# A change to a kernel

A Trainium2 kernel in raw Bass. Each change is traced through the code before it is run; then its result is given, and at the end why.

## The inputs

From the reference program:

~~~python
kernel_name = 'mk_seq_postln_d1_jaxref_r4_b56138'
_drawn_inputs = setup_inputs
def setup_inputs(seed: int=0):
    np.random.seed(seed)
    _w = jnp.asarray
    def _L0_attn_setup():
        import jax, jax.numpy as jnp
        import numpy as np
        import math
        D_MODEL = 512
        NUM_HEADS = 16
        HEAD_DIM = D_MODEL // NUM_HEADS
        key = jax.random.key(seed)
        k_x, k_wqkv, k_bqkv, k_wo, k_bo = jax.random.split(key, 5)
        B, S = (2, 512)
        scale = 1.0 / math.sqrt(D_MODEL)
        return {'x': jax.random.normal(k_x, (B, S, D_MODEL), dtype=jnp.float32), 'w_qkv': jax.random.normal(k_wqkv, (3 * D_MODEL, D_MODEL), dtype=jnp.float32) * scale, 'b_qkv': jax.random.normal(k_bqkv, (3 * D_MODEL,), dtype=jnp.float32) * 0.01, 'w_out': jax.random.normal(k_wo, (D_MODEL, D_MODEL), dtype=jnp.float32) * scale, 'b_out': jax.random.normal(k_bo, (D_MODEL,), dtype=jnp.float32) * 0.01}
    _L0_attn_in = _L0_attn_setup()
    def _L0_ffn_setup():
        import jax, jax.numpy as jnp
        import numpy as np
        ZERO_POINT = 128.0
        def _dequant(wq, scale):
            return (wq.astype(jnp.float32) - ZERO_POINT) * scale[:, None]
        key = jax.random.key(seed)
        ks = jax.random.split(key, 7)
        H, I = (512, 2048)
        B, S = (2, 512)
        hidden_state = jax.random.normal(ks[0], (B, S, H), dtype=jnp.float32)
        gate_w = jax.random.randint(ks[1], (I, H), 0, 64, dtype=jnp.int32)
        up_w = jax.random.randint(ks[2], (I, H), 0, 64, dtype=jnp.int32)
        down_w = jax.random.randint(ks[3], (H, I), 0, 64, dtype=jnp.int32)
        gate_scale = jax.random.uniform(ks[4], (I,), dtype=jnp.float32) * 0.02
        up_scale = jax.random.uniform(ks[5], (I,), dtype=jnp.float32) * 0.02
        down_scale = jax.random.uniform(ks[6], (H,), dtype=jnp.float32) * 0.02
        return {'hidden_state': hidden_state, 'gate_w': gate_w, 'gate_scale': gate_scale, 'up_w': up_w, 'up_scale': up_scale, 'down_w': down_w, 'down_scale': down_scale}
    _L0_ffn_in = _L0_ffn_setup()
    _d = {'L0_attn_x': _L0_attn_in['x'], 'L0_attn_w_qkv': _L0_attn_in['w_qkv'], 'L0_attn_b_qkv': _L0_attn_in['b_qkv'], 'L0_attn_w_out': _L0_attn_in['w_out'], 'L0_attn_b_out': _L0_attn_in['b_out'], 'L0_ffn_gate_w': _L0_ffn_in['gate_w'], 'L0_ffn_gate_scale': _L0_ffn_in['gate_scale'], 'L0_ffn_up_w': _L0_ffn_in['up_w'], 'L0_ffn_up_scale': _L0_ffn_in['up_scale'], 'L0_ffn_down_w': _L0_ffn_in['down_w'], 'L0_ffn_down_scale': _L0_ffn_in['down_scale']}
    _x0 = _d['L0_attn_x']
    _d['L0_attn_x'] = jax.random.normal(jax.random.fold_in(jax.random.key(seed), 1), (4, 512, 512), dtype=_x0.dtype)
    del _x0
    return _d
def setup_inputs(seed=0):
    import zlib
    import numpy as np
    out = dict(_drawn_inputs(seed))
    spreads = {}
    factors = {}
    for name, (base, spread) in spreads.items():
        noise = np.random.default_rng([zlib.crc32(name.encode()), seed]).standard_normal(out[name].shape)
        drawn = base * np.exp(spread * noise) if base else spread * noise
        out[name] = jnp.asarray(drawn.astype(out[name].dtype))
    for name, factor in factors.items():
        out[name] = (out[name] * factor).astype(out[name].dtype)
    return out
~~~

## The kernel

This version passes the check below. Parts that the changes do not touch are left out, as marked.

~~~python
# ... lines 1 to 6 stand in the diff
    ALU, ACT = mybir.AluOpType, mybir.ActivationFunctionType
    P = 128
    B, S, D = x.shape
    HD = 32
    H = D // HD
    I = gate_w.shape[0]
    ND = D // P
    NT = S // P
    NI = I // P
    HG = P // HD
    NG = H // HG
# ... lines 18 to 24 stand in the diff
    ZERO_POINT = 128.0
    FLOOR = -3.0e38
    TPR = 4
    NROUND = (NE + D) // (P * TPR)
    STACK = 3 * HD
# ... lines 30 to 59 stand in the diff
    out_v = out.rearrange("b (t p) d -> b p t d", p=P)
    gate_v = gate_w.rearrange("(i p) d -> i p d", p=P)
    up_v = up_w.rearrange("(i p) d -> i p d", p=P)
    down_v = down_w.rearrange("(t p) (r c) -> r t p c", p=P, c=TPR * P)
    FIRST_PIECES = [("g", 0), ("u", 0)] + [("d", 0, t) for t in range(ND)]
# ... lines 65 to 68 left out
    WEIGHTS = [p for p in PIECES if p[0] != "y"]
    INTS = 8
    SHIFTS = 4
    TURNS = list(range(9)) + [("y", 0)] + list(range(9, 12)) + [("y", 2)] + list(range(12, NI))
    def of_batch(view, b):
        return view[bass.ds(b, 1)].rearrange("o p t d -> (o p) t d")
    ctx = ExitStack()
    with ctx:
        def sb(name, shape, dt=F32, where=ctx):
            return where.enter_context(nc.sbuf_tensor(name, shape, dt))
        def sem(name):
            return ctx.enter_context(nc.semaphore(name))
# ... lines 81 to 86 left out
        z_tok = sb("z_tok", [P, NT, D])
# ... lines 88 to 92 left out
        att = ExitStack()
        q_stack = [sb(f"q_stack{i}", [STACK, HG, S], F32R, att) for i in range(2)]
        k_stack = [sb(f"k_stack{i}", [STACK, HG, S], F32R, att) for i in range(2)]
        wT_hi = sb("wT_hi", [P, ND, NE + D], F32R, att)
        wT_lo = sb("wT_lo", [P, ND, NE + D], F32R, att)
        q_hi = sb("q_hi", [P, S], F32R, att)
        q_lo = sb("q_lo", [P, S], F32R, att)
        k_hi = sb("k_hi", [P, S], F32R, att)
        k_lo = sb("k_lo", [P, S], F32R, att)
        v_tok = sb("v_tok", [P, NT, D], F32, att)
        attT_hi = sb("attT_hi", [P, NG, S], F32R, att)
        attT_lo = sb("attT_lo", [P, NG, S], F32R, att)
        causal = sb("causal", [P, S], F32, att)
        row_max = sb("row_max", [P, NT, HG], F32, att)
        neg_max = sb("neg_max", [P, NT, HG], F32, att)
        row_sum = sb("row_sum", [P, NT, HG], F32, att)
        inv_sum = sb("inv_sum", [P, NT, HG], F32, att)
        inv_wide = sb("inv_wide", [P, 2, NT, HG, HD], F32, att)
        invT = sb("invT", [P, S], F32, att)
        attT = sb("attT", [P, 2, S], F32, att)
        bias_qk = sb("bias_qk", [P, 2 * NG], F32, att)
        bias_v = sb("bias_v", [P, D], F32, att)
        bias_o = sb("bias_o", [P, D], F32, att)
        P_WIDTH = [(qb + 1) * P for qb in range(NT)]
        P_FIRST = [HG * sum(P_WIDTH[:qb]) for qb in range(NT)]
        probs_sb = sb("probs_sb", [P, HG * sum(P_WIDTH)], F32, att)
        probs = [probs_sb[:, P_FIRST[qb]:P_FIRST[qb] + HG * P_WIDTH[qb]].rearrange("p (j k) -> p j k", j=HG)
                 for qb in range(NT)]
        probsT = sb("probsT", [P, 4, HG, P], F32, att)
        w_stage = [t.rearrange("p (s d) -> p s d", s=TPR) for t in
                   (probs_sb[:, 0:TPR * D], probs_sb[:, TPR * D:2 * TPR * D],
                    probsT.rearrange("p n j q -> p (n j q)"))] + [z_tok[:, :, :]]
        att.close()
        ffn = ExitStack()
        w_int = sb("w_int", [P, INTS, D], I32, ffn)
        w_shift = sb("w_shift", [P, SHIFTS, D], F32, ffn)
        d_scale = sb("d_scale", [P, D], F32, ffn)
# ... lines 130 to 141 left out
        bank = [ctx.enter_context(nc.psum_tensor(f"bank{i}", [P, 512], F32)) for i in range(8)]
        pj, score, pT, pv_acc = bank[0:2], bank[2:4], bank[4:6], bank[6:8]
# ... lines 144 to 154 left out
        z_loaded = sem("z_loaded")
        res_ready = sem("res_ready")
        pj_full = sem_pair("pj_full")
        pj_drained = sem_pair("pj_drained")
# ... lines 159 to 164 left out
        exp_done = sem("exp_done")
        inv_done = sem("inv_done")
        inv_widened = sem("inv_widened")
# ... lines 168 to 172 left out
        att_ready = sem("att_ready")
        z_done = sem("z_done")
        stat_done = sem("stat_done")
        mv_done = sem("mv_done")
        var_done = sem("var_done")
        rstd_done = sem("rstd_done")
        y1_done = sem("y1_done")
        y1_stored = sem("y1_stored")
# ... lines 181 to 206 left out
        def wait_alone(eng, sem, value):
            value = eng.to_reg(value) if not isinstance(value, int) else value
            eng.wait_ge(consts_ready, 1)
            eng.wait_ge(sem, value)
        def turns_of(ahead):
            return TURNS if ahead else list(range(NI))
        def piece_place(piece):
            kind, n = piece[:2]
# ... lines 215 to 236 left out
        def _(sp):
            def load_w(r):
                src = w_qkv[r * TPR * P:(r + 1) * TPR * P, :] if r < NE // (TPR * P) else w_out
                sp.dma_start(w_stage[r], src.rearrange("(s p) d -> p s d", p=P)).then_inc(w_loaded[r], 16)
            for r in range(2):
                load_w(r)
            sp.dma_start(x_tok[:, :, :], x_v[0]).then_inc(x_loaded, 16)
            for r in range(2, NROUND):
                load_w(r)
            with nc.allow_non_contiguous_dma(reason="a bias per partition"):
                for j in range(HG):
                    sp.dma_start(bias_qk[j:P:HG, :],
                                 b_qkv[0:2 * D].rearrange("(c j d) -> j d c", j=HG, d=HD)[j]).then_inc(bias_loaded, 16)
            sp.dma_start(bias_v[:, :], b_qkv[2 * D:3 * D].partition_broadcast(P)).then_inc(bias_loaded, 16)
            sp.dma_start(bias_o[:, :], b_out.partition_broadcast(P)).then_inc(bias_loaded, 16)
            sp.wait_ge(w_full, NROUND * TPR)
            sp.dma_start(z_tok[:, :, :], x_v[0]).then_inc(z_loaded, 16)
            def stack(jobs, b, r):
                wait_alone(sp, pj_drained[jobs.bank("k", r)], jobs.done("k", r))
                if r >= 2:
                    wait_alone(sp, score_full, b * (UNITS * HG) + (r - 1) * (NT * HG))
                for n, (qs, ks) in enumerate(((q_hi, k_hi), (q_hi, k_lo), (q_lo, k_hi))):
                    to = slice(HD * n, HD * (n + 1))
                    sp.dma_start(q_stack[r % 2][to, :, :].bitcast(F32), qs[:, :].bitcast(F32)).then_inc(stacked, 16)
                    sp.dma_start(k_stack[r % 2][to, :, :].bitcast(F32), ks[:, :].bitcast(F32)).then_inc(stacked, 16)
            stack(front_jobs, 0, 0)
            stack(front_jobs, 0, 1)
            def store_y1(b):
                for t in range(NT):
# ... lines 266 to 284 stand in the diff
            batch(B - 1, False, False)
            def load_piece(m):
                kind, n = WEIGHTS[m][:2]
                if m >= INTS:
                    sp.wait_ge(fw_shifted, m - INTS + 1)
                src = gate_v[n] if kind == "g" else up_v[n] if kind == "u" else down_v[n, WEIGHTS[m][2]]
                sp.dma_start(w_int[:, m % INTS, :], src).then_inc(fw_loaded[m % INTS], 16)
            sp.wait_ge(score_full, B * UNITS * HG)
            for m in range(INTS):
                load_piece(m)
            with nc.allow_non_contiguous_dma(reason="a scale per partition"):
# ... lines 296 to 302 stand in the diff
            store_y1(B - 1)
            sp.wait_ge(y1_stored, 16 * B * NT)
            sp.dma_start(z_tok[:, :, :], y1_v[0]).then_inc(r_loaded, 16)
            for m in range(INTS, len(WEIGHTS)):
                load_piece(m)
            def store_out(b):
                for t in range(NT):
                    wait_alone(sp, out_done, b * NT + t + 1)
                    sp.dma_start(of_batch(out_v, b)[:, t, :], z_tok[:, t, :]).then_inc(out_stored, 16)
            def ffn_batch(b, ahead):
                if ahead:
                    wait_alone(sp, yT_kept, b * ND)
                    sp.dma_start(x_tok[:, :, :], of_batch(y1_v, b + 1)).then_inc(y_loaded, 16)
                store_out(b - 1)
                wait_alone(sp, out_stored, b * (16 * NT))
                sp.dma_start(z_tok[:, :, :], of_batch(y1_v, b)).then_inc(r_loaded, 16)
# ... lines 319 to 322 left out
            sp.wait_ge(out_stored, 16 * B * NT)
        @block.gpsimd
        def _(pool):
# ... lines 326 to 335 left out
                pool.wait_ge(var, b + 1)
                nc.gpsimd.tensor_tensor(ln_rstd[:, :], ln_var[:, :], half_power[:, :], ALU.pow).then_inc(rstd, 1)
            def batch(b, first):
                for u in range(UNITS):
                    g, qb = divmod(u, NT)
                    wait_alone(pool, inv_done, b * UNITS + u + 1)
                    nc.gpsimd.tensor_copy(inv_wide[:, g % 2, qb, :, :],
# ... lines 343 to 349 stand in the diff
                        last.then_inc(res_ready, 1)
            batch(0, True)
            with pool.Fori(1, B) as b:
                batch(b, False)
            root(B - 1, var_done, rstd_done)
            with pool.Fori(0, B) as b:
                root(b, var2_done, rstd2_done)
        @block.scalar
        def _(act):
            act.wait_ge(consts_ready, 1)
            nc.scalar.activation(ln_rstd[:, :], half_power[:, :], ACT.Exp).then_inc(pT_evicted[0], 1)
            with act.Fori(0, NROUND // 2) as r:
                for s in range(TPR):
                    act.wait_ge(w_full, r * TPR + s + 1)
                    nc.scalar.activation(by_row(wT_hi, r * (TPR * P) + s * P),
                                         w_bank[s][:, :].rearrange("p (c j d) -> p c j d", c=ND, j=HG),
                                         ACT.Copy).then_inc(w_hi_done, 1)
            act.wait_ge(bias_loaded, 16 * (HG + 2))
            def x_hi(jobs, c):
                act.wait_ge(pj_full[jobs.bank("x", c)], jobs.done("x", c))
                nc.scalar.activation(xT_hi[:, c, :], pj[jobs.bank("x", c)][:, :], ACT.Copy).then_inc(x_hi_done, 1)
            def qk_hi(jobs, b, kind, r):
                n = "qk".index(kind)
                act.wait_ge(pj_full[jobs.bank(kind, r)], jobs.done(kind, r))
                if r >= 1:
                    act.wait_ge(stacked, (b * NG + r) * STACK_DMAS)
                chunk = n * NG + r % NG
                nc.scalar.activation((q_hi, k_hi)[n][:, :], pj[jobs.bank(kind, r)][:, :], ACT.Identity,
                                     bias=bias_qk[:, chunk:chunk + 1]).then_inc(qk_hi_done, 1)
            def exponentials(b, u, j):
                act.wait_ge(neg_done, b * UNITS + u + 1)
                qb = u % NT
                nc.scalar.activation(probs[qb][:, j, :], probs[qb][:, j, :], ACT.Exp, bias=neg_max[:, qb, j:j + 1],
                                     scale=SCALE, accum_out=row_sum[:, qb, j:j + 1]).then_inc(exp_done, 1)
            def att_hi(b, g):
                act.wait_ge(att_done, b * NG + g + 3)
                nc.scalar.activation(attT_hi[:, g, :], attT[:, g % 2, :], ACT.Copy).then_inc(att_hi_done, 1)
            for c in range(ND):
                x_hi(front_jobs, c)
            for r in range(2):
                if r == 1:
                    with act.Fori(NROUND // 2, NROUND) as r2:
                        for s in range(TPR):
                            act.wait_ge(w_full, r2 * TPR + s + 1)
                            nc.scalar.activation(wT_hi[:, :, bass.ds(r2 * (TPR * P) + s * P, P)],
                                                 w_bank[s][:, :].rearrange("p (c e) -> p c e", c=ND),
                                                 ACT.Copy).then_inc(w_hi_done, 1)
                for kind in "qk":
                    qk_hi(front_jobs, 0, kind, r)
# ... lines 399 to 414 stand in the diff
                        if j < HG // 2 and (ahead or u + 1 < UNITS):
                            exponentials(b, u + 1, 2 * j)
                            exponentials(b, u + 1, 2 * j + 1)
                        if g > 0 and s == 2:
                            att_hi(b, g - 1)
# ... lines 420 to 428 stand in the diff
                                     ACT.Copy).then_inc(piece_evicted(PIECES[n])[0], 1)
            def gate_out(b, i, bank):
                act.wait_ge(gate_full, b * NI + i + 1)
                nc.scalar.activation(silu[:, i % 2, :], bank[:, :], ACT.Silu,
# ... lines 433 to 436 left out
            def y_hi(b):
                act.wait_ge(up_full, (b + 1) * NI)
                for c in range(ND):
                    act.wait_ge(yT_kept, b * ND + c + 1)
# ... lines 441 to 453 left out
            def ffn_batch(b, ahead):
                turns = turns_of(ahead)
                for n, i in enumerate(turns):
                    if isinstance(i, tuple):
                        for c in (i[1], i[1] + 1):
                            act.wait_ge(yT_full, (b - 1) * ND + c + 1)
# ... lines 460 to 470 left out
        def _(dve):
# ... lines 472 to 474 left out
            with dve.Fori(0, NROUND // 2) as r:
                for s in range(TPR):
                    first = r * (TPR * P) + s * P
                    dve.wait_ge(w_hi_done, r * TPR + s + 1)
                    nc.vector.tensor_tensor(by_row(wT_lo, first),
                                            w_bank[s][:, :].rearrange("p (c j d) -> p c j d", c=ND, j=HG),
                                            by_row(wT_hi, first).bitcast(F32), ALU.subtract).then_inc(w_free, 1)
            dve.wait_ge(bias_loaded, 16 * (HG + 2))
            dve.wait_ge(consts_ready, 1)
            def x_lo(jobs, count, c):
                dve.wait_ge(x_hi_done, count + c + 1)
                nc.vector.tensor_tensor(xT_lo[:, c, :], pj[jobs.bank("x", c)][:, :], xT_hi[:, c, :].bitcast(F32),
                                        ALU.subtract).then_inc(pj_drained[jobs.bank("x", c)], 1)
            def qk_lo(jobs, b, kind, r):
                n = "qk".index(kind)
                chunk = n * NG + r % NG
                dve.wait_ge(qk_hi_done, (b * NG + r) * 2 + n + 1)
                nc.vector.scalar_tensor_tensor(
                    out=(q_lo, k_lo)[n][:, :], in0=pj[jobs.bank(kind, r)][:, :], scalar=bias_qk[:, chunk:chunk + 1],
                    in1=(q_hi, k_hi)[n][:, :].bitcast(F32), op0=ALU.add,
                    op1=ALU.subtract).then_inc(pj_drained[jobs.bank(kind, r)], 1)
            def values(jobs, t):
                dve.wait_ge(pj_full[jobs.bank("v", t)], jobs.done("v", t))
                nc.vector.tensor_tensor(v_tok[:, t, :], pj[jobs.bank("v", t)][:, :], bias_v[:, :],
                                        ALU.add).then_inc(pj_drained[jobs.bank("v", t)], 1)
            def tile_max(b, u, j):
                qb = u % NT
                w = P_WIDTH[qb]
                wait_alone(dve, score_full, (b * UNITS + u) * HG + j + 1)
                nc.vector.tensor_tensor_reduce(
                    out=probs[qb][:, j, :], in0=score[j % 2][:, 0:w], in1=causal[:, S - w:S], scale=1.0, scalar=FLOOR,
                    op0=ALU.add, op1=ALU.max, accum_out=row_max[:, qb, j:j + 1]).then_inc(max_done, 1)
            def negate_max(b, u):
                qb = u % NT
                dve.wait_ge(max_done, (b * UNITS + u + 1) * HG)
                nc.vector.tensor_scalar(neg_max[:, qb, :], row_max[:, qb, :], -SCALE, None, ALU.mult).then_inc(neg_done, 1)
            def inverse_sum(b, u):
                qb = u % NT
                dve.wait_ge(exp_done, (b * UNITS + u + 1) * HG)
                nc.vector.reciprocal(inv_sum[:, qb, :], row_sum[:, qb, :]).then_inc(inv_done, 1)
            def keep_inverse(jobs, g):
                dve.wait_ge(pj_full[jobs.bank("r", g)], jobs.done("r", g))
                nc.vector.tensor_copy(invT[:, :], pj[jobs.bank("r", g)][:, :]).then_inc(pj_drained[jobs.bank("r", g)], 1)
            def normalise(jobs, b, g):
                dve.wait_ge(pj_drained[jobs.bank("r", g)], jobs.done("r", g))
                dve.wait_ge(pv_full, b * NG + g + 1)
                nc.vector.tensor_tensor(attT[:, g % 2, :], pv_acc[g % 2][:, :], invT[:, :], ALU.mult).then_inc(att_done, 1)
            def att_lo(b, g):
                dve.wait_ge(att_hi_done, b * NG + g + 1)
                nc.vector.tensor_tensor(attT_lo[:, g, :], attT[:, g % 2, :], attT_hi[:, g, :].bitcast(F32),
                                        ALU.subtract).then_inc(att_ready, 1)
            def statistics(b, t, stat, mv):
                nc.vector.bn_stats(ln_stat[:, t, :], z_tok[:, t, :]).then_inc(stat, 1)
                wait_alone(dve, stat, b * NT + t + 1)
                nc.vector.bn_aggr(ln_mv[:, t, :], ln_stat[:, t, :]).then_inc(mv, 1)
            def variance(b, mv, var):
                dve.wait_ge(mv, (b + 1) * NT)
                nc.vector.tensor_scalar(ln_var[:, :], ln_mv[:, :, 1], EPS, None, ALU.add).then_inc(var, 1)
            def apply_norm(b, t, rstd, done):
                dve.wait_ge(rstd, b + 1)
                nc.vector.tensor_scalar(z_tok[:, t, :], z_tok[:, t, :], ln_mv[:, t, 0:1], ln_rstd[:, t:t + 1],
                                        ALU.subtract, ALU.mult).then_inc(done, 1)
            for c in range(ND):
                x_lo(front_jobs, 0, c)
            for kind in "qk":
                qk_lo(front_jobs, 0, kind, 0)
            with dve.Fori(NROUND // 2, NROUND) as r:
                for s in range(TPR):
                    col = bass.ds(r * (TPR * P) + s * P, P)
                    dve.wait_ge(w_hi_done, r * TPR + s + 1)
                    nc.vector.tensor_tensor(wT_lo[:, :, col], w_bank[s][:, :].rearrange("p (c e) -> p c e", c=ND),
                                            wT_hi[:, :, col].bitcast(F32), ALU.subtract).then_inc(w_free, 1)
            for t in range(NT):
                values(front_jobs, t)
            for u in range(AHEAD):
                for j in range(HG):
                    tile_max(0, u, j)
# ... lines 552 to 559 stand in the diff
                        s = qb * HG + j
                        if ahead or u + AHEAD < UNITS:
                            tile_max(b, u + AHEAD, j)
                        if j <= qb and block_of(u, j) % 2 == 1:
# ... lines 564 to 599 stand in the diff
            batch(B - 1, False, False)
            def shift_piece(m):
                dve.wait_ge(fw_loaded[m % INTS], 16 * (m // INTS + 1))
                if m >= SHIFTS:
                    dve.wait_ge(piece_full, PIECES.index(WEIGHTS[m - SHIFTS]) + 1)
                nc.vector.tensor_scalar(w_shift[:, m % SHIFTS, :], w_int[:, m % INTS, :], -ZERO_POINT, None,
                                        ALU.add).then_inc(fw_shifted, 1)
            def hidden(b, i, bank):
                dve.wait_ge(up_full, b * NI + i + 1)
                dve.wait_ge(silu_done, b * NI + i + 1)
                nc.vector.scalar_tensor_tensor(out=hid[:, i % 2, :], in0=bank[:, :], scalar=u_scale[:, i:i + 1],
# ... lines 611 to 614 left out
            def y_lo(b):
                for c in range(ND):
                    dve.wait_ge(yT_hi_done, b * ND + c + 1)
# ... lines 618 to 624 left out
            def finish(b):
                dve.wait_ge(r_loaded, b * 16 + 16)
                for t in range(NT):
                    dve.wait_ge(d_done, b * NT + t + 2)
                    nc.vector.tensor_tensor(z_tok[:, t, :], d_scaled[:, t, :], z_tok[:, t, :], ALU.add).then_inc(z2_done, 1)
# ... lines 630 to 667 left out
        def split_product(acc, a_hi, a_lo, b_hi, b_lo, first, last):
            nc.tensor.matmul(acc, a_hi, b_hi, start=first, stop=False)
            nc.tensor.matmul(acc, a_hi, b_lo, start=False, stop=False)
            return nc.tensor.matmul(acc, a_lo, b_hi, start=False, stop=last)
        @block.tensor
        def _(pe):
            pe.wait_ge(consts_ready, 1)
            def transpose_weights(r):
                pe.wait_ge(w_loaded[r], 16)
                for s in range(TPR):
                    if r >= 1:
                        pe.wait_ge(w_free, (r - 1) * TPR + s + 1)
                    for c in range(ND):
                        last = nc.tensor.transpose(w_bank[s][:, c * P:(c + 1) * P], w_stage[r][:, s, c * P:(c + 1) * P],
                                                   ident[:, :])
                    last.then_inc(w_full, 1)
            def bank_for(jobs, *job):
                if jobs.before_it(*job) is not None:
                    pe.wait_ge(pj_drained[jobs.bank(*job)], jobs.before_it(*job))
                return pj[jobs.bank(*job)]
            def transpose_x(jobs, b, c):
                if c == 0:
                    pe.wait_ge(x_loaded, b * 16 + 16)
                acc = bank_for(jobs, "x", c)
                for t in range(NT):
                    last = nc.tensor.transpose(acc[:, t * P:(t + 1) * P], x_tok[:, t, c * P:(c + 1) * P], ident[:, :])
                last.then_inc(pj_full[jobs.bank("x", c)], 1)
            def project(jobs, x_jobs, r):
                for n, kind in enumerate("qk"):
                    acc = bank_for(jobs, kind, r)
                    e = slice(n * D + r % NG * P, n * D + (r % NG + 1) * P)
                    for c in range(ND):
                        if x_jobs is not None and n == 0:
                            pe.wait_ge(pj_drained[x_jobs.bank("x", c)], x_jobs.done("x", c))
                        first, final = c == 0, c == ND - 1
                        nc.tensor.matmul(acc[:, :], wT_hi[:, c, e], xT_hi[:, c, :], start=first, stop=False)
                        yield
                        nc.tensor.matmul(acc[:, :], wT_hi[:, c, e], xT_lo[:, c, :], start=False, stop=False)
                        yield
                        last = nc.tensor.matmul(acc[:, :], wT_lo[:, c, e], xT_hi[:, c, :], start=False, stop=final)
                        if final:
                            last.then_inc(pj_full[jobs.bank(kind, r)], 1)
                        yield
            def project_values(jobs, t):
                acc = bank_for(jobs, "v", t)
                tok = slice(t * P, (t + 1) * P)
                for c in range(ND):
                    last = split_product(acc[:, :], xT_hi[:, c, tok], xT_lo[:, c, tok], wT_hi[:, c, 2 * D:3 * D],
# ... lines 716 to 727 left out
            def transpose_block(b, u, kb):
# ... lines 729 to 731 left out
                for j in range(HG):
                    if kb == 0:
                        pe.wait_ge(exp_done, (b * UNITS + u) * HG + j + 1)
                    last = nc.tensor.transpose(pT[n % 2][:, j * P:(j + 1) * P], probs[qb][:, j, kb * P:(kb + 1) * P],
                                               ident[:, :])
                last.then_inc(pT_full, 1)
            def weighted_values(b, u, kb):
# ... lines 739 to 742 left out
                pe.wait_ge(pT_evicted[n % 2], b * (NG * BLOCKS // 2) + n // 2 + 2)
                for j in range(HG):
                    h = g * HG + j
                    last = nc.tensor.matmul(pv_acc[g % 2][j * HD:(j + 1) * HD, qb * P:(qb + 1) * P],
                                            v_tok[:, kb, h * HD:(h + 1) * HD], probsT[:, n % 4, j, :],
                                            start=kb == 0, stop=kb == qb)
                if qb == NT - 1 and kb == qb:
                    last.then_inc(pv_full, 1)
            def transpose_inverse(jobs, b, g):
                acc = bank_for(jobs, "r", g)
                pe.wait_ge(inv_widened, b * UNITS + (g + 1) * NT)
                for qb in range(NT):
                    last = nc.tensor.transpose(acc[:, qb * P:(qb + 1) * P],
                                               inv_wide[:, g % 2, qb, :, :].rearrange("p j d -> p (j d)"), ident[:, :])
                last.then_inc(pj_full[jobs.bank("r", g)], 1)
            for r in range(NROUND // 2):
                transpose_weights(r)
            for c in range(ND):
                transpose_x(front_jobs, 0, c)
            pe.wait_ge(w_free, NROUND // 2 * TPR)
            for _ in project(front_jobs, front_jobs, 0):
                pass
# ... lines 765 to 768 left out
                project_values(front_jobs, t)
            work = project(front_jobs, None, 1)
            for u in range(AHEAD):
                for j in range(HG):
                    scores(0, u, j)
# ... lines 774 to 786 stand in the diff
                            scores(b, u + AHEAD, j)
                        if j <= qb:
                            transpose_block(b, u, j)
# ... lines 790 to 820 stand in the diff
                for t in range(NT):
                    last = nc.tensor.transpose(acc[:, t * P:(t + 1) * P], x_tok[:, t, c * P:(c + 1) * P], ident[:, :])
                return last
            def transpose_piece(n):
# ... lines 825 to 827 left out
                acc = piece_bank[n % 2]
                if piece[0] == "y":
                    transpose_y(1, piece[1], acc).then_inc(piece_full, 1)
# ... lines 831 to 833 left out
                for c in range(TPR):
                    last = nc.tensor.transpose(acc[:, c * P:(c + 1) * P], w_shift[:, m % SHIFTS, c * P:(c + 1) * P],
                                               ident[:, :])
                last.then_inc(piece_full, 1)
            def gate_up(b, i, n, arrived):
                cols = slice(i * P, (i + 1) * P)
                for kind, w, acc, full in (("g", gateT, gate_acc, gate_full), ("u", upT, up_acc, up_full)):
                    if isinstance(b, int) and b == 0:
                        pe.wait_ge(*piece_evicted((kind, i)))
                    for c in range(ND):
                        if i == 0 and kind == "g":
                            arrived(c)
                        nc.tensor.matmul(acc[n][:, :], w[:, c, cols], xT_hi[:, c, :], start=c == 0, stop=False)
                        last = nc.tensor.matmul(acc[n][:, :], w[:, c, cols], xT_lo[:, c, :], start=False, stop=c == ND - 1)
                    last.then_inc(full, 1)
            def down(b, i):
# ... lines 850 to 852 left out
                for t in range(NT):
                    tok = slice(t * P, (t + 1) * P)
                    nc.tensor.matmul(down_acc[t][:, :], hid_hi[:, i % 2, tok], downT[:, i, :], start=i == 0, stop=False)
                    last = nc.tensor.matmul(down_acc[t][:, :], hid_lo[:, i % 2, tok], downT[:, i, :], start=False,
# ... lines 857 to 863 stand in the diff
                n += 1
            for i in range(NI):
                if i >= 1:
                    pe.wait_ge(hid_done, i)
                gate_up(0, i, 0, lambda c: pe.wait_ge(pj_drained[last_jobs.bank("x", c)], last_jobs.done("x", c)))
# ... lines 869 to 871 left out
                if i >= 1:
                    if (i - 1) % TPR == 0:
                        pe.wait_ge(*piece_evicted(("d", (i - 1) // TPR, ND - 1)))
                    down(0, i - 1)
            down(0, NI - 1)
            pe.wait_ge(yT_kept, ND)
            def ffn_batch(b, ahead):
                turns = turns_of(ahead)
                for n, i in enumerate(turns):
                    if n >= 2:
                        before = turns[n - 2]
                        if isinstance(before, tuple):
                            pe.wait_ge(yT_kept, b * ND + before[1] + 2)
                        else:
                            pe.wait_ge(hid_done, b * NI + before + 1)
# ... lines 887 to 890 left out
                    gate_up(b, i, n % 2, lambda c: pe.wait_ge(yT_done, (b - 1) * ND + c + 1))
# ... lines 892 to 899 left out
def kernel(**inputs):
# ... lines 901 to 906 left out
    for name in _INS:
        a = _np.ascontiguousarray(inputs[name])
        arrays[f"in_{name}_dram"] = a
        args.append(nc.dram_tensor(f"in_{name}_dram", a.shape, _mybir.dt.from_np(a.dtype), kind="ExternalInput").ap())
    shape = inputs['L0_attn_x'].shape
    args.append(nc.dram_tensor("out_0_dram", shape, _mybir.dt.float32, kind="ExternalOutput").ap())
# ... lines 913 to 915 left out
~~~

## The check

Each version is built for the chip and then run in the instruction-level simulator with its race detector on. The run must end, and the outputs must be finite and agree with the reference within bounds. A version can fail by a data race, a semaphore race, a deadlock, NaN or inf, wrong values, a read of memory that it has not written, or a refusal by the build. The simulator fills memory that was never written with NaN and refuses most reads of bytes that still belong to an earlier tile.

## Change 1, to the kernel above

~~~diff
--- before.py
+++ after.py
@@ -1,6 +1,7 @@
 import concourse.bass as bass
 from concourse import mybir
 from contextlib import ExitStack
+from itertools import chain
 def postln_block_kernel(nc: bass.Bass, x, w_qkv, b_qkv, w_out, b_out, gate_w, gate_scale, up_w, up_scale,
                         down_w, down_scale, out):
     F32, F32R, I32 = mybir.dt.float32, mybir.dt.float32r, mybir.dt.int32
@@ -18,7 +19,8 @@
     NE = 3 * D
     UNITS = NG * NT
     BLOCKS = NT * (NT + 1) // 2
-    NORM_AT = 2
+    NORM_AT = 5
+    STEPS = NT * HG
     AHEAD = 2
     SCALE = float(HD) ** -0.5
     EPS = 1e-5
@@ -30,30 +32,45 @@
     STACK_DMAS = 6 * 16
     FRONT = ([("x", c) for c in range(ND)] + [("q", 0), ("k", 0)] + [("v", t) for t in range(NT)] +
              [("q", 1), ("k", 1)])
-    def batch_jobs(ahead):
+    def filling(first, ahead, g):
+        jobs = [("q", g + 2), ("k", g + 2)] if ahead or g + 2 < NG else []
+        if g == 0 and not first:
+            return jobs + [("o", t) for t in range(NT)], [4, 5] * (STEPS // 2)
+        pause = 2 if g == NG - 2 else 0
+        return jobs, [0] * pause + [2] * 12 + [0] * (4 - pause) if jobs else [0] * STEPS
+    def filled(first, ahead):
+        over = {}
+        for g in range(NG):
+            jobs, counts = filling(first, ahead, g)
+            for n, job in enumerate(jobs):
+                step = next(s for s in range(STEPS) if sum(counts[:s + 1]) >= 3 * ND * (n + 1))
+                over.setdefault(g * STEPS + step + 1, []).append(job)
+        return over
+    def batch_jobs(first, ahead):
         jobs = []
         for g in range(NG):
-            if ahead or g + 2 < NG:
-                jobs += [("q", g + 2), ("k", g + 2)]
-            jobs += [("r", g)]
+            jobs += filling(first, ahead, g)[0]
             if g == NG - 3:
                 jobs += [("x", c) for c in range(ND)]
-        return jobs + [("v", t) for t in range(NT) if ahead] + [("o", t) for t in range(NT)]
-    PER_BATCH = len(batch_jobs(True))
-    assert PER_BATCH % 2 == 0
+            jobs += [("r", g)]
+        return jobs + [("v" if ahead else "f", t) for t in range(NT)]
+    IN_FIRST, PER_BATCH = len(batch_jobs(True, True)), len(batch_jobs(False, True))
+    assert IN_FIRST % 2 == 0 and PER_BATCH % 2 == 0
     class Jobs:
-        def __init__(self, b, jobs, before):
-            self.b, self.before = b, before
+        def __init__(self, batches, jobs, before):
+            self.batches = batches
             self.place = {job: before + n for n, job in enumerate(jobs)}
         def bank(self, *job):
             return self.place[job] % 2
         def done(self, *job):
-            return self.b * (PER_BATCH // 2) + self.place[job] // 2 + 1
+            return self.batches * (PER_BATCH // 2) + self.place[job] // 2 + 1
         def before_it(self, *job):
             return None if self.place[job] < 2 else self.done(*job) - 1
     front_jobs = Jobs(0, FRONT, 0)
-    def jobs_of(b, ahead):
-        return Jobs(b, batch_jobs(ahead), len(FRONT))
+    def jobs_of(b, first, ahead):
+        if first:
+            return Jobs(0, batch_jobs(True, ahead), len(FRONT))
+        return Jobs(b - 1, batch_jobs(False, ahead), len(FRONT) + IN_FIRST)
     y1_dram = nc.dram_tensor("y1_scratch", (B * S, D), F32, kind="Internal").ap()
     x_v = x.rearrange("b (t p) d -> b p t d", p=P)
     y1_v = y1_dram.rearrange("(b t p) d -> b p t d", p=P, t=NT)
@@ -266,19 +283,20 @@
                     wait_alone(sp, y1_done, b * NT + t + 1)
                     sp.dma_start(of_batch(y1_v, b)[:, t, :], z_tok[:, t, :]).then_inc(y1_stored, 16)
             def batch(b, first, ahead):
-                jobs = jobs_of(b, ahead)
+                jobs = jobs_of(b, first, ahead)
                 if ahead:
                     sp.dma_start(x_tok[:, :, :], of_batch(x_v, b + 1)).then_inc(x_loaded, 16)
                 else:
                     sp.wait_ge(y1_stored, 16 * NT)
                     sp.dma_start(x_tok[:, :, :], y1_v[0]).then_inc(x_loaded, 16)
-                if not first:
-                    store_y1(b - 1)
-                    wait_alone(sp, y1_stored, b * (16 * NT))
-                    sp.dma_start(z_tok[:, :, :], of_batch(x_v, b)).then_inc(z_loaded, 16)
                 for g in range(NG):
                     if ("k", g + 2) in jobs.place:
                         stack(jobs, b, g + 2)
+                    if g == 0 and not first:
+                        store_y1(b - 1)
+                    if g == 1 and not first:
+                        wait_alone(sp, y1_stored, b * (16 * NT))
+                        sp.dma_start(z_tok[:, :, :], of_batch(x_v, b)).then_inc(z_loaded, 16)
             batch(0, True, True)
             with sp.Fori(1, B - 1) as b:
                 batch(b, False, True)
@@ -296,7 +314,7 @@
                 sp.dma_start(g_scale[:, :], gate_scale.rearrange("(c p) -> p c", p=P)).then_inc(scales_loaded, 16)
                 sp.dma_start(u_scale[:, :], up_scale.rearrange("(c p) -> p c", p=P)).then_inc(scales_loaded, 16)
             sp.dma_start(d_scale[:, :], down_scale.partition_broadcast(P)).then_inc(scales_loaded, 16)
-            last_jobs = jobs_of(B - 1, False)
+            last_jobs = jobs_of(B - 1, False, False)
             for c in range(ND - 2, ND):
                 sp.wait_ge(pj_full[last_jobs.bank("x", c)], last_jobs.done("x", c))
             sp.dma_start(x_tok[:, :, :], y1_v[1]).then_inc(y_loaded, 16)
@@ -343,7 +361,7 @@
                                           inv_sum[:, qb, :].unsqueeze(2).broadcast_to((P, HG, HD))).then_inc(inv_widened, 1)
                     if u == NORM_AT and not first:
                         root(b - 1, var_done, rstd_done)
-                    if u == UNITS // 2:
+                    if u == UNITS - NT:
                         pool.wait_ge(z_loaded, b * 16 + 16)
                         for t in range(NT):
                             last = nc.gpsimd.tensor_tensor(z_tok[:, t, :], z_tok[:, t, :], bias_o[:, :], ALU.add)
@@ -399,16 +417,15 @@
                     if r == 1 and kind == "q":
                         for j in range(HG):
                             exponentials(0, 0, j)
-            def batch(b, ahead):
-                jobs = jobs_of(b, ahead)
+            def batch(b, first, ahead):
+                jobs, over = jobs_of(b, first, ahead), filled(first, ahead)
                 for u in range(UNITS):
                     g, qb = divmod(u, NT)
                     for j in range(HG):
                         s = qb * HG + j
-                        if ("q", g + 2) in jobs.place and s == 6:
-                            qk_hi(jobs, b, "q", g + 2)
-                        if ("k", g + 2) in jobs.place and s == 12:
-                            qk_hi(jobs, b, "k", g + 2)
+                        for kind, n in over.get(u * HG + j, []):
+                            if kind in "qk":
+                                qk_hi(jobs, b, kind, n)
                         if j <= qb and block_of(u, j) % 2 == 0:
                             evict_block(act, 0, b, block_of(u, j),
                                         lambda o, i: nc.scalar.activation(o, i, ACT.Copy))
@@ -420,9 +437,10 @@
                         if g == NG - 3 and s >= 12:
                             x_hi(jobs, s - 12)
                 att_hi(b, NG - 1)
-            with act.Fori(0, B - 1) as b:
-                batch(b, True)
-            batch(B - 1, False)
+            batch(0, True, True)
+            with act.Fori(1, B - 1) as b:
+                batch(b, False, True)
+            batch(B - 1, False, False)
             def evict_piece(n):
                 act.wait_ge(piece_full, n + 1)
                 nc.scalar.activation(piece_place(PIECES[n]), piece_bank[n % 2][:, :].rearrange("p (c e) -> p c e", c=TPR),
@@ -552,8 +570,16 @@
                 negate_max(0, u)
                 qk_lo(front_jobs, 0, "qk"[u], 1)
             inverse_sum(0, 0)
+            def outputs(jobs, kind, b, t):
+                dve.wait_ge(pj_full[jobs.bank(kind, t)], jobs.done(kind, t))
+                if t == 0:
+                    dve.wait_ge(res_ready, b + 1)
+                nc.vector.tensor_tensor(z_tok[:, t, :], pj[jobs.bank(kind, t)][:, :], z_tok[:, t, :],
+                                        ALU.add).then_inc(pj_drained[jobs.bank(kind, t)], 1)
+                dve.wait_ge(pj_drained[jobs.bank(kind, t)], jobs.done(kind, t))
+                statistics(b, t, stat_done, mv_done)
             def batch(b, first, ahead):
-                jobs = jobs_of(b, ahead)
+                jobs, over = jobs_of(b, first, ahead), filled(first, ahead)
                 for u in range(UNITS):
                     g, qb = divmod(u, NT)
                     for j in range(HG):
@@ -564,36 +590,33 @@
                             evict_block(dve, 1, b, block_of(u, j), nc.vector.tensor_copy)
                         if j == 2 and (ahead or u + 1 < UNITS):
                             inverse_sum(b, u + 1)
+                        if g > 0 and s == 0:
+                            keep_inverse(jobs, g - 1)
                         if g > 0 and s == 1:
                             normalise(jobs, b, g - 1)
                         if g > 0 and s == 3:
                             att_lo(b, g - 1)
-                        if s == 13:
-                            keep_inverse(jobs, g)
-                        if u == NORM_AT - 1 and j == HG - 1 and not first:
-                            variance(b - 1, mv_done, var_done)
-                        if u == NORM_AT + 1 and not first:
+                        if u == NORM_AT and not first:
                             apply_norm(b - 1, j, rstd_done, y1_done)
-                        if ("q", g + 2) in jobs.place and s == 6:
-                            qk_lo(jobs, b, "q", g + 2)
-                        if ("k", g + 2) in jobs.place and s == 12:
-                            qk_lo(jobs, b, "k", g + 2)
+                        for kind, n in over.get(u * HG + j, []):
+                            if kind in "qk":
+                                qk_lo(jobs, b, kind, n)
+                            else:
+                                outputs(jobs, kind, b - 1, n)
                         if g == NG - 3 and s >= 12:
                             x_lo(jobs, (b + 1) * ND, s - 12)
                     if ahead or u + AHEAD < UNITS:
                         negate_max(b, u + AHEAD)
+                    if u == NORM_AT - 1 and not first:
+                        variance(b - 1, mv_done, var_done)
+                keep_inverse(jobs, NG - 1)
                 normalise(jobs, b, NG - 1)
                 att_lo(b, NG - 1)
-                if ahead:
-                    for t in range(NT):
+                for t in range(NT):
+                    if ahead:
                         values(jobs, t)
-                dve.wait_ge(res_ready, b + 1)
-                for t in range(NT):
-                    dve.wait_ge(pj_full[jobs.bank("o", t)], jobs.done("o", t))
-                    nc.vector.tensor_tensor(z_tok[:, t, :], pj[jobs.bank("o", t)][:, :], z_tok[:, t, :],
-                                            ALU.add).then_inc(pj_drained[jobs.bank("o", t)], 1)
-                    dve.wait_ge(pj_drained[jobs.bank("o", t)], jobs.done("o", t))
-                    statistics(b, t, stat_done, mv_done)
+                    else:
+                        outputs(jobs, "f", b, t)
             batch(0, True, True)
             with dve.Fori(1, B - 1) as b:
                 batch(b, False, True)
@@ -774,13 +797,27 @@
                     for _ in range(3):
                         next(work)
             next(work, None)
-            def batch(b, ahead):
-                jobs = jobs_of(b, ahead)
+            def project_out(jobs, kind, b, t):
+                if t == 0:
+                    pe.wait_ge(att_ready, (b + 1) * NG)
+                acc = bank_for(jobs, kind, t)
+                tok = slice(t * P, (t + 1) * P)
+                for c in range(NG):
+                    for n, (a, w) in enumerate(((attT_hi, wT_hi), (attT_hi, wT_lo), (attT_lo, wT_hi))):
+                        last = nc.tensor.matmul(acc[:, :], a[:, c, tok], w[:, c, NE:NE + D], start=c == 0 and n == 0,
+                                                stop=c == NG - 1 and n == 2)
+                        if c == NG - 1 and n == 2:
+                            last.then_inc(pj_full[jobs.bank(kind, t)], 1)
+                        yield
+            def batch(b, first, ahead):
+                jobs = jobs_of(b, first, ahead)
                 waiting = None
                 for u in range(UNITS):
                     g, qb = divmod(u, NT)
-                    if qb == 0 and ("q", g + 2) in jobs.place:
-                        work = project(jobs, jobs if g + 2 == NG else None, g + 2)
+                    if qb == 0:
+                        spread, counts = filling(first, ahead, g)
+                        work = chain(project(jobs, jobs if g + 2 == NG else None, g + 2) if spread else [],
+                                     *(project_out(jobs, "o", b - 1, t) for kind, t in spread if kind == "o"))
                     for j in range(HG):
                         s = qb * HG + j
                         if ahead or u + AHEAD < UNITS:
@@ -790,31 +827,24 @@
                         if waiting:
                             weighted_values(b, *waiting)
                         waiting = (u, j) if j <= qb else None
-                        if ("q", g + 2) in jobs.place and s < 12:
+                        for _ in range(counts[s]):
                             next(work)
-                            next(work)
-                            if s == 11:
-                                next(work, None)
-                        if s == 12:
-                            transpose_inverse(jobs, b, g)
                         if g == NG - 3 and s >= 12:
                             transpose_x(jobs, b + 1, s - 12)
+                    if qb == NT - 1:
+                        transpose_inverse(jobs, b, g)
                 weighted_values(b, *waiting)
-                if ahead:
-                    for t in range(NT):
+                for t in range(NT):
+                    if ahead:
                         project_values(jobs, t)
-                pe.wait_ge(att_ready, (b + 1) * NG)
-                for t in range(NT):
-                    acc = bank_for(jobs, "o", t)
-                    tok = slice(t * P, (t + 1) * P)
-                    for c in range(NG):
-                        last = split_product(acc[:, :], attT_hi[:, c, tok], attT_lo[:, c, tok], wT_hi[:, c, NE:NE + D],
-                                             wT_lo[:, c, NE:NE + D], c == 0, c == NG - 1)
-                    last.then_inc(pj_full[jobs.bank("o", t)], 1)
-            with pe.Fori(0, B - 1) as b:
-                batch(b, True)
-            batch(B - 1, False)
-            last_jobs = jobs_of(B - 1, False)
+                    else:
+                        for _ in project_out(jobs, "f", b, t):
+                            pass
+            batch(0, True, True)
+            with pe.Fori(1, B - 1) as b:
+                batch(b, False, True)
+            batch(B - 1, False, False)
+            last_jobs = jobs_of(B - 1, False, False)
             def transpose_y(b, c, acc):
                 if c == 0:
                     pe.wait_ge(y_loaded, b * 16)
@@ -857,7 +887,7 @@
                                             stop=i == NI - 1)
                 last.then_inc(down_full, 1)
             for t in range(NT - 2, NT):
-                pe.wait_ge(pj_drained[last_jobs.bank("o", t)], last_jobs.done("o", t))
+                pe.wait_ge(pj_drained[last_jobs.bank("f", t)], last_jobs.done("f", t))
             n = 0
             for piece in FIRST_PIECES:
                 transpose_piece(n)
~~~

### Trace

1. Hunks in order.
 - Import of `chain`.
 - `NORM_AT` goes 2 to 5; `STEPS` = 16.
 - `filling`, `filled`, `batch_jobs` and `Jobs` renumber the users of the two `pj` banks, `pj_full` and `pj_drained`. Output projection of batch b-1 moves into group 0 of batch b as jobs "o"; the last batch keeps "f" at its end.
 - SP: `store_y1(b-1)` goes after `stack(2)`, the `z_tok` load after `stack(3)`.
 - `last_jobs` takes three arguments.
 - Pool: the bias add to `z_tok` moves from u=8 to u=12.
 - ACT: `qk_hi` placed by `over`; batch 0 peeled.
 - DVE: `outputs` added; `keep_inverse(g)` moves from s=13 of group g to s=0 of group g+1 (after the loop for g=3); `variance`, `apply_norm` move.
 - PE: `project_out` generator; `transpose_inverse(g)` moves from s=12 to after the last unit of g; `f` in the tail wait.

2. Generator counts. NG=NT=HG=ND=4, UNITS=16, B=4. `project` yields 24 times, `project_out` 12. Group 0 of a later batch has 24+48=72 steps, and `[4, 5] * 8` sums to 72. Other groups that have jobs use 24 against `[2]*12`, and g=2 then has two zeros in front and two behind, 16 entries. No `StopIteration` arises, and every `then_inc` precedes its yield.

3. Bank parity. FRONT holds 12 jobs, IN_FIRST 8+4+4+4=20, PER_BATCH 24. Batch 1 starts at place 32 with `batches`=0, batch 2 adds 12 per bank. In batch b≥1: q2 0, k2 1, o0..o3 2..5, r0 6, q3 7, k3 8, x 9..12, r1 13, q4 14, k4 15, r2 16, q5 17, k5 18, r3 19, v 20..23. Last batch: r1 13, r2 14, r3 15, f 16..19. PE issues in that order.

4. Does DVE drain each bank in that order? Group 0 cumulative counts are 4, 9, 13, 18, 22, 27, 31, 36, 40, 45, 49, 54, 58, 63, 67, 72, so keys are q2 3, k2 6, o0 8, o1 11, o2 14, o3 16. At step 16 `keep_inverse(jobs, 0)` runs before `outputs` of o3, the reverse of PE order. r0 is on the even bank (place 38) and o3 on the odd (37), so each bank's count still rises in order.

5. Can PE stall for ever? o0 starts at step 5 and needs q2 drained (DVE step 3). o1 starts at 8 and needs k2 (6). o2 starts at 10 and needs o0 (8). o3 starts at 13 and needs o1 (11). r0 comes after step 15 and needs o2 (14). q3 at step 16 needs o3, drained at DVE step 16, whose own needs (scores, r0, o3 itself) PE issues earlier. No cycle in the steps walked.

6. Norm chain: `variance` at the end of u=4 follows o3 at u=4, j=0. Pool's `root` at u=5 needs `inv_done` of unit 5, raised at DVE u=4, j=2. `apply_norm` at u=5 then runs; SP stores y1, performs `stack(3)` (k3 drained at step 28), waits `y1_stored` at b*64 and reloads `z_tok`; Pool adds the bias at u=12. Batch b+1's `outputs` waits `res_ready`. This closes without a cycle.

7. Is `attT_hi` overwritten while o3 still reads it? `att_hi(b, 0)` waits for `att_done`, from `normalise`, which waits for `pv_full`. PE issues that after o3, and the Trainium skill's TensorE page says matmuls complete in program order. Safe.

8. `keep_inverse` and `transpose_inverse` carried waits that other code may have leaned on, so their neighbours matter. `inv_wide[:, g % 2]`: Pool's write for unit 4g follows `inv_done`, hence `exp_done` and the scores of unit 4g, issued at PE u=4g-2, after `transpose_inverse(g-2)`. Ordered still.

9. `inv_sum[:, qb, :]` has four slots. DVE writes one in `inverse_sum(b, u)`, whose only wait is `dve.wait_ge(exp_done, (b * UNITS + u + 1) * HG)`. Pool reads it in the copy to `inv_wide`, announcing `inv_widened`. Unit 4 overwrites slot 0, which Pool read for unit 0. What keeps the write behind the read?

10. Before: `inverse_sum(b, u + 1)` fires at j==2, so unit 4 is written at u=3, s=14. `keep_inverse(jobs, 0)` stood at s=13 and waited `pj_full` of r0, which PE raises only after `pe.wait_ge(inv_widened, b * UNITS + (g + 1) * NT)`, that is ≥ 4. So Pool's reads of units 0..3 happened before DVE's s=14. That was the ordering edge.

11. After: r0's transpose is issued after u=3 and `keep_inverse(jobs, 0)` sits at u=4, s=0, while the write of unit 4 into slot 0 is still at u=3, j=2. The edge now arrives two steps after the write. Units 5, 6, 7 are written at u=4, 5, 6, j=2, behind the edge; only slot 0 is exposed.

12. Does another path lead from Pool to DVE in time? The signals that Pool raises in its `batch` are `inv_widened` (read by PE in `transpose_inverse`), `rstd_done` (DVE at u=5) and `res_ready` (DVE, in `outputs`). In batch 0 at u=3 no wait on any of them has run: "o" is absent, `apply_norm` is skipped, PE has not reached `inv_widened`. The `exp_done` chain goes ACT, `neg_done`, DVE, PE scores, none from Pool. Nothing orders Pool's read of unit 0 with DVE's reciprocal of unit 4.

13. The gap repeats: unit 8 over unit 4 in batch 0 at u=7, where the last edge (r0) covers only units 0..3. In later batches `rstd_done` at u=5 does cover unit 4, but unit 4 over unit 0 stays open. Unit 0 of the next batch over unit 12, at u=15, is open too. In time Pool probably reads early, so values may come out right; the accesses are unordered nonetheless.

14. Remaining places: `normalise` reads `invT` behind its wait on `pj_drained`, and the next `keep_inverse` rewrites it behind `att_lo`, whose wait on `att_hi_done` follows ACT's wait on `att_done`. `ln_rstd` is rewritten by Pool after `var_done`. `w_int` loads wait for all scores as before. Some DVE and Pool lines are left out, but `inverse_sum` and its call are printed whole.

15. Weighing: job numbering, banks and the norm chain hold, no deadlock was found. The one fault is the write after read on `inv_sum` slot 0, unordered on every schedule and met first in batch 0 at u=3. The forecast is a data race between Pool's copy and DVE's reciprocal.

Verdict before the run: it fails with a data race (chance of passing: 9 in 100).

### Result

The version failed with a data race.

~~~text
RaceCondition: Single-core race (core 0)
WRITE(inv_sum) without proper synchronization with prior op READ(inv_sum) which is Pool instruction #11, but this WRITE is only synchronized with Pool instructions through #10.
Prior Instruction I-499 :  PL TensorCopy wait:S[inv_done]>=1 out=[dt.float32@inv_wide_set:[[1024, 128], [1, 128]]] in=[dt.float32@inv_sum_set:[[16, 128], [1, 4], [0, 32]]]  update:S[inv_widened]++1
Current Instruction I-2150 : DVE Reciprocal wait:S[exp_done]>=20 out=[dt.float32@inv_sum_set:[[16, 128], [1, 4]]] in=[dt.float32@row_sum_set:[[16, 128], [1, 4]]]  update:S[inv_done]++1
~~~

## Trying a fix

Step 11 found it: the Pool copy waiting `inv_done` >= 1 is unit 0, the DVE reciprocal waiting `exp_done` >= 20 is unit 4. Each group's first reciprocal must follow `keep_inverse`, whose wait already covers Pool's reads; the slots of step 13 need the same order.

~~~diff
--- before.py
+++ after.py
@@ -589,8 +589,9 @@
                         if j <= qb and block_of(u, j) % 2 == 1:
                             evict_block(dve, 1, b, block_of(u, j), nc.vector.tensor_copy)
-                        if j == 2 and (ahead or u + 1 < UNITS):
+                        if j == 2 and qb < NT - 1:
                             inverse_sum(b, u + 1)
                         if g > 0 and s == 0:
                             keep_inverse(jobs, g - 1)
+                            inverse_sum(b, u)
                         if g > 0 and s == 1:
                             normalise(jobs, b, g - 1)
@@ -611,4 +612,6 @@
                         variance(b - 1, mv_done, var_done)
                 keep_inverse(jobs, NG - 1)
+                if ahead:
+                    inverse_sum(b, UNITS)
                 normalise(jobs, b, NG - 1)
                 att_lo(b, NG - 1)
~~~

Units 4, 8 and 12 and the next batch's unit 0 are now inverted behind the transpose that waits for all four Pool reads of the previous group; the other slots already follow it. Every unit is still inverted once. The delayed `inv_done` is needed only by Pool, and the transpose before it needs only earlier units, so no cycle appears. A fault hidden elsewhere in the moved norm chain is the remaining risk. Chance of passing: 84 in 100.

The patched version passed the check.

The pass confirms the order for `inv_sum`, in the simulator: the patched version was not run on a chip. The patch cures the fault with no new wait and keeps the change's new job order. It gives up the early reciprocal of each group's first unit (batch 0's unit 0 stays where it was), now at s=0 of its own group and, for the next batch, after the loop. The two hunks passed together, so neither is proven alone.

## Why change 1 failed

The overwrite of an `inv_sum` slot needs an edge from Pool's read of it, and `inverse_sum` itself waits only on `exp_done`, which no Pool instruction raises; for unit 4 over unit 0 no other chain of waits brings Pool's read in either. Before the change, `keep_inverse` stood one step ahead of the first overwrite and carried that edge. The rule is the Trainium skill's overview page: engines run independently, and unsynchronised access to the same memory is a real hazard. On a chip the values could be wrong if Pool lagged (not run).

The trace in hindsight. The forecast was right. Steps 9 to 12 decided it, and they hold. Step 13's list of further open overwrites is short by one: unit 12 over unit 8, at u=11, was open too, because the last edge then, r1, covers Pool's reads only through unit 7. It is the same fault, and the patched version orders it with the others. That version's pass also settles, for the simulator, the deadlock, bank-order and overwrite doubts of steps 3 to 8. Step 14 admits left-out DVE and Pool lines; step 12 also rests on `evict_block` and `scores`, whose bodies are left out. The race message, with the write synchronised only through Pool #10, shows that no path ran through them.

To carry over. When a change moves an instruction later in an engine's stream, list the buffers whose reuse its wait was protecting for neighbouring instructions, and compare its new step with every overwrite of those slots, not only the first.
